# A change to a kernel

A Trainium2 kernel in raw Bass. Each change is traced through the code before it is run; then its result is given, and at the end why.

## The inputs

From the reference program:

~~~python
kernel_name = 'mk_gnn_resnorm_d4_gnn_r8_0a070f'
~~~

The reference program's inputs, by name, type and shape:

~~~text
x: float32 [1024, 512]
src: int32 [16384]
dst: int32 [16384]
L0_gnn_W: float32 [512, 512]
L0_gnn_b: float32 [512]
L0_gnn_diffusion_weights: float32 [4]
L1_gnn_W: float32 [512, 512]
L1_gnn_b: float32 [512]
L2_gnn_wc: float32 [512, 512]
L2_gnn_wn: float32 [512, 512]
L2_gnn_bias: float32 [512]
L3_gnn_Ws: float32 [8, 512, 64]
L3_gnn_Wb: float32 [8, 64]
L3_gnn_a_w: float32 [8, 128]
L3_gnn_a_b: float32 [8]
~~~

## The kernel

This version passes the check below. Parts that the changes do not touch are left out, as marked.

~~~python
from contextlib import ExitStack
import concourse.bass as bass
from concourse import mybir
from concourse.alu_op_type import AluOpType as ALU
F32 = mybir.dt.float32
F16 = mybir.dt.float16
BF16 = mybir.dt.bfloat16
I32 = mybir.dt.int32
ACT = mybir.ActivationFunctionType
AX = mybir.AxisListType.X
P = 128
N = 1024
D = 512
E = 16384
NT = N // P
KT = D // P
HALF = 512
H = 8
DH = D // H
STEPS = 3
EPS = 1e-5
SLOPE = 0.2
GROUP = 256
NG = E // GROUP
NC = GROUP // P
QC = 4
NQ = E // (QC * P)
WIN0 = 10
KEYS = NT * (NQ - 1 + WIN0)
# ... lines 30 to 36 stand in the diff
ASCALE = 1.0 / 32
EXACT = 2048.0
YW = 2 * (DH + 1)
OS = 9
# ... lines 41 to 52 stand in the diff
CZ, AHEAD = 4, 4
DENSE_BANK = (6, 7, 0, 1, 2, 3, 4, 5, 6, 7, 0, 1, 6, 7, 0, 1)
DENSE_BEFORE = {8: 0, 9: 1, 10: 2, 11: 3, 12: 8, 13: 9, 14: 10, 15: 11}
EARLY = 4
LAST_BANKS = ((0, 3), (3, 6), (6, NT))
def window(q):
    return q + WIN0
def build(nc, x, xT, src, dst, W0, b0, dw, W1T, b1, wc, wn, b2, W3, W3T, b3, b3T, aw, ab, out):
    with ExitStack() as ctx:
        def sb(name, shape, dt):
            return ctx.enter_context(nc.sbuf_tensor(name, shape, dt))
        def sem(name):
            return ctx.enter_context(nc.semaphore(name))
        ps = ctx.enter_context(nc.psum_tensor("ps", [P, NT, HALF], F32))
        c32 = sb("c32", [P, NT, N], F32)
        cst = sb("cst", [P, NT, N], F16)
        cts = sb("cts", [P, NT, N], F16)
        adj = sb("adj", [P, NT, N], F16)
# ... lines 71 to 73 left out
        xTs = sb("xTs", [P, 2, KT, N], F16)
        xT32 = xTs[:].rearrange("p v k n -> p (v k n)").bitcast(F32).rearrange("p (k n) -> p k n", k=KT)
        big = sb("big", [P, 4 * 2 * KT * D + 4 * NT * D], F16)
        WS = 4 * 2 * KT * D
        ws = big[:, 0:WS].rearrange("p (s v k n) -> p s v k n", s=4, v=2, k=KT)
        cur = big[:, WS:].rearrange("p (s v a b) -> p s v a b", s=2, v=2, a=NT)
        spare = cur[:, 1, 1].rearrange("p a b -> p (a b)").bitcast(F32)
        w0raw = cur[:, 1, 0].rearrange("p a b -> p (a b)").bitcast(F32).rearrange("p (k n) -> p k n", k=KT)
        stage = xTs[:].rearrange("p v k n -> p (v k n)").bitcast(F32).rearrange(
            "p (s k n) -> p s k n", s=2, k=KT)
# ... lines 84 to 86 left out
        w3t = wx[:, 0:KT, :]
        SLOT = {"W0": 0, "W1": 1, "wc": 2, "wn": 3, "W3": 0}
        c_left = adj
        ct_left = acc[:].rearrange("p a b -> p (a b)").bitcast(F16).rearrange("p (a n) -> p a n", a=NT)
        y0 = 2 * KT * D
# ... lines 92 to 96 left out
        uf = big[:, 0:2 * KT * D].bitcast(F32).rearrange("p (q n) -> p q n", q=2)
        OW = OS * (DH + 1)
        cfree = c32[:].rearrange("p a n -> p (a n)")
        dense_end = NT * H * (DH + 1)
        dense = cfree[:, 0:dense_end].rearrange("p (t h d) -> p t h d", t=NT, h=H)
        above = cfree[:, dense_end:dense_end + AHEAD * N // 2].bitcast(BF16).rearrange("p (b n) -> p b n", b=AHEAD)
        comb = cfree[:, dense_end + AHEAD * N // 2:dense_end + AHEAD * N // 2 + 2 * OW].rearrange(
            "p (q t d) -> p q t d", q=2, t=OS)
# ... lines 105 to 111 stand in the diff
        aflat = adj[:].rearrange("p a b -> p (a b)")
        h0 = QC * KEYS
        iota_rep = aflat[:, 0:h0].rearrange("p (k c) -> p k c", c=QC)
        hot_key = aflat[:, h0:h0 + RING * QC * KEYS].rearrange("p (r n) -> p r n", r=RING)
        tflat = cts[:].rearrange("p a b -> p (a b)")
# ... lines 117 to 120 left out
        tmp = cst[0:NG].rearrange("p a b -> p (a b)").bitcast(F32).rearrange("p (f e) -> p f e", e=GROUP)
        tmpi = cst[0:NG].rearrange("p a b -> p (a b)").bitcast(I32).rearrange("p (f e) -> p f e", e=GROUP)
        e_dst, e_src, i_hi, i_lo = (tmpi[:, i, :] for i in range(4))
        f_rel, f_neg, f_bad, f_lo, f_place, f_key, f_cell, f_far = (tmp[:, i, :] for i in range(4, 12))
        row_i = sb("row_i", [NG, 2], I32)
        width = sb("width", [NG, 1], F32)
        top = sb("top", [NG, 1], F32)
        base = sb("base", [NG, 1], F32)
        first_i = sb("first_i", [1, 3, NG], I32)
        zero = sb("zero", [P, 1], F32)
        early = sb("early", [P, 2 * NG * NC], F32)
        nslo = early[:, 0:NG * NC].rearrange("p (g c) -> p g c", c=NC)
        key16 = early[:, NG * NC:3 * NG * NC // 2].bitcast(F16).rearrange("p (g c) -> p g c", c=NC)
        lo16 = early[:, 3 * NG * NC // 2:2 * NG * NC].bitcast(F16).rearrange("p (g c) -> p g c", c=NC)
        far = spare[:, 3 * D:3 * D + NC * NG].rearrange("p (g c) -> p g c", c=NC)
# ... lines 136 to 152 left out
        st = sb("st", [P, 2, 6], F32)
        mv = sb("mv", [P, 2, 2], F32)
        std = sb("std", [P, NT], F32)
        rstd = sb("rstd", [P, NT], F32)
        nmr = sb("nmr", [P, NT], F32)
# ... lines 158 to 163 stand in the diff
        uT = vc[0:H * NT].rearrange("p a n -> p (a n)")
        wxh = xTs[:].rearrange("p v k n -> p (v k n)").bitcast(F32)[:, 0:2 * NT * (DH + 1)].rearrange(
            "p (q t d) -> p q t d", q=2, t=NT)
        rden = sb("rden", [P, 2, 4], F32)
        vb = sb("vb", [P, NT, H], F32)
# ... lines 169 to 174 left out
        ln16 = sb("ln16", [P, 1], F32)
# ... lines 176 to 194 left out
        S = Semaphores()
        def settle(pool):
            pool.wait_ge(S["const_ready"], 12)
# ... lines 198 to 201 left out
        def spread(t, q, n):
            return chunks(t, q).unsqueeze(1).broadcast_to([P, n, QC])
        def lo_by_act(q):
            return q > 1 and q % 3 != 1
        def h_bank(t):
# ... lines 207 to 213 stand in the diff
            return engine.value_load(flags[0:1, i:i + 1], min_val=0, max_val=1) > 0
        def bank16(t):
            return ps[:, t, :].bitcast(F16)
        block = ctx.enter_context(nc.Block())
        @block.sync
        def _(sp):
            sp.dma_start(e_dst, dst.rearrange("(g e) -> g e", e=GROUP)).then_inc(S["edges"], 16)
            sp.dma_start(e_src, src.rearrange("(g e) -> g e", e=GROUP)).then_inc(S["edges"], 16)
            sp.dma_start(first_i[:, 0, :], dst.rearrange("(a g e) -> a g e", a=1, e=GROUP)[:, :, 0],
                         allow_slow_non_contiguous=True).then_inc(S["edges"], 16)
            sp.dma_start(dwb[:], dw.rearrange("(a d) -> a d", a=1).broadcast_to([P, STEPS + 1])).then_inc(S["dw_in"], 16)
            sp.dma_start(xT32, xT.rearrange("(k p) n -> p k n", p=P)).then_inc(S["xT_in"], 16)
            sp.dma_start(w0raw, W0.rearrange("(k p) n -> p k n", p=P)).then_inc(S["w_in0"], 16)
            sp.dma_start(w3t, W3T.rearrange("(k p) n -> p k n", p=P)).then_inc(S["w_in5"], 16)
            sp.dma_start(xcur[:], x.rearrange("(t p) d -> p t d", p=P)).then_inc(S["x_in"], 16)
            sp.dma_start(b0w, b0.rearrange("(a d) -> a d", a=1).broadcast_to([P, D])).then_inc(S["small_in"], 16)
            for i, b in enumerate((b1, b2, b3)):
                sp.dma_start(bb[:, i, :], b.rearrange("(a d) -> a d", a=1).broadcast_to([P, D])).then_inc(S["small_in"], 16)
# ... lines 232 to 238 stand in the diff
                for u in range(2):
                    c0 = VCOL * u + q
                    sp.dma_start(flat[q * DH:(q + 1) * DH, c0:c0 + 3 * step + 1:step],
                                 aw.rearrange("(j q) (u p) -> q u p j", q=2, p=DH)[q, u],
                                 allow_slow_non_contiguous=True).then_inc(S["small_in"], 16)
            sp.wait_ge(S["h_done"], NT)
            for n, w in enumerate((W1T, wc, wn, W3)):
                if n >= 2:
                    sp.wait_ge(S["w_lo"], n - 1)
                sp.dma_start(stage[:, n % 2], w.rearrange("(k p) n -> p k n", p=P)).then_inc(S[f"w_in{n + 1}"], 16)
            sp.wait_ge(S["uT_in"], 1)
            sp.dma_start(u_rows.rearrange("h (t p) -> (h t) p", p=P), uT).then_inc(S["u_kept"], 16)
            sp.wait_ge(S["u_kept"], 16)
            sp.wait_ge(S["wx_done"], NT)
            for h in range(2):
                sp.dma_start(uf[:, h], u_rows[h:h + 1].broadcast_to([P, N])).then_inc(S[f"uf_in{h}"], 16)
            for t in range(NT):
                sp.wait_ge(S["out_odd" if t % 2 else "out_even"], t // 2 + 1)
                sp.dma_start(out.rearrange("(t p) d -> t p d", p=P)[t], xcur[:, t, :]).then_inc(S["out_done"], 16)
            sp.wait_ge(S["out_done"], 16 * NT)
        SMALL = 16 * 11
        @block.gpsimd
        def _(pool):
            pool.iota(row_i[:, 0:1], [[0, 1]], base=0, channel_multiplier=1).then_inc(S["cols"], 1)
            pool.iota(first_i[:, 1, :].rearrange("p (q two) -> p q two", two=2), [[-1, NQ], [0, 2]],
                      base=N - WIN0, channel_multiplier=0).then_inc(S["cols"], 1)
            pool.memset(zero[:], 0.0).then_inc(S["cols"], 1)
# ... lines 266 to 287 stand in the diff
            pool.tensor_tensor(f_cell, f_cell, f_far, ALU.add).then_inc(S["far_a"], 1)
            pool.wait_ge(S["far_a"], 3)
# ... lines 290 to 295 stand in the diff
            def weighted_bias(pos, t):
# ... lines 297 to 302 stand in the diff
            split_lo(2, "wc", stage[:, 1])
            pool.wait_ge(S["bias_in"], 1)
            for pos, t in enumerate(ORDER):
                weighted_bias(pos, t)
            split_lo(3, "wn", stage[:, 0])
            pool.wait_ge(S["acc_b"], NT)
            split_lo(4, "W3", stage[:, 1])
# ... lines 310 to 337 left out
        def _(act):
            def copy(o, i, scale=1.0, **kw):
                return act.activation(o, i, ACT.Copy, scale=scale, **kw)
            act.wait_ge(S["cols"], 3)
            part = c32[:, 0:ZERO_ACT, :].rearrange("p a n -> p (a n)")
            copy(part, zero[:].broadcast_to([P, ZERO_ACT * N])).then_inc(S["c32z"], 1)
            def split_hi(n, name, raw):
                act.wait_ge(S[f"w_in{n}"], 16)
                copy(raw, raw, WSCALE).then_inc(S["w64"], 1)
                act.wait_ge(S["w64"], n)
                copy(ws[:, SLOT[name], 0], raw).then_inc(S["w_hi"], 1)
            act.wait_ge(S["tr"], 1)
# ... lines 350 to 356 stand in the diff
                    act.wait_ge(S["lo_act"], i - 1)
                for c in range(QC):
                    act.activation(square[:, i % 2, c, :], iota_lo[:], ACT.Square,
                                   bias=chunks(nslo[:], mine[i])[:, c:c + 1]).then_inc(S["lo_square"], 1)
            def lo_hots(i):
# ... lines 362 to 367 left out
            def h_upper(t):
                act.wait_ge(S["h_done"], t + 1)
                copy(cur[:, 0, 0, t, :], ps[:, h_bank(t), :]).then_inc(S["h_hi"], 1)
                copy(acc[:, t, :], ps[:, h_bank(t), :], dwb[:, 0:1]).then_inc(S["acc0"], 1)
# ... lines 372 to 374 left out
            for i, q in enumerate(mine):
# ... lines 376 to 378 left out
                if mine[i - 1] <= FAR_QUAD < q:
                    act.wait_ge(S["tr"], 3)
                    copy(far, by_chunk(ps[:, 5, 0:E // P])).then_inc(S["far_in"], 1)
                if h_quad(tiles_up) + 2 <= q:
                    h_upper(tiles_up)
# ... lines 384 to 395 stand in the diff
                    split_hi(n, ("W1", "wc", "wn", "W3")[n - 1], stage[:, (n - 1) % 2])
                for pos, t in enumerate(ORDER):
                    act.wait_ge(S["step_done"], (k - 1) * NT + pos + 1)
                    copy(cur[:, k % 2, 0, t, :], ps[:, t, :], invdeg[:, t:t + 1]).then_inc(S["step_hi"], 1)
            def norm(layer, t, i):
                n = t + (layer * NT + 1)
                act.wait_ge(S["moments"], n)
                act.activation(std[:, bass.ds(t, 1)], mv[:, i, 1:2], ACT.Sqrt, bias=epsc[:]).then_inc(S["std_ready"], 1)
# ... lines 404 to 408 left out
            def xT_evict(layer, t, i):
                act.wait_ge(S["xT_done"], t + (layer * NT + 1))
                copy(xTs[:, :, :, bass.ds(t * P, P)].rearrange("p v k n -> p (v k) n"),
                     bank16(i).rearrange("p (a n) -> p a n", n=P)).then_inc(S["xT_in2"], 1)
            def z_hi(layer, t, i):
                if layer == 2:
                    act.wait_ge(S["uvc_done"], t + 1)
                    act.wait_ge(S["y_lo"], t + 1)
                    for e, f in enumerate((1.0, SLOPE)):
                        act.activation(yf[:, i, :, e, DH], ps[:, 2 + i, VCOL:VCOL + H], ACT.Exp, scale=f / WSCALE,
                                       bias=ln16[:]).then_inc(S["exp_in"], 1)
# ... lines 420 to 423 left out
                    copy(yh[:, t, 0], yf[:, i].rearrange("p h e d -> p h (e d)")).then_inc(S["y_hi"], 1)
                else:
                    act.wait_ge(S["z_done"], t + (layer * NT + 1))
                    copy(cur[:, 0, 0, t, :], ps[:, 4 + i, :], 1 / WSCALE).then_inc(S["z_hi"], 1)
            act.activation(std[:, 0:1], epsc[:], ACT.Sqrt).then_inc(S["warm"], 1)
            act.wait_ge(S["warm"], 1)
            for layer in range(3):
# ... lines 431 to 445 left out
                if layer == 2:
                    act.activation(std[:, 0:1], epsc[:], ACT.Exp).then_inc(S["warm"], 1)
# ... lines 448 to 459 left out
            act.sem_inc(S["e_ready"], 2)
            z_hi(2, NT - 1, 1)
            act.wait_ge(S["uT_done"], 1)
            copy(uT, ps[0:H * NT, 2, 0:P]).then_inc(S["uT_in"], 1)
            act.wait_ge(S["y_lo"], NT + 2)
            act.wait_ge(S["mode"], 1)
            with act.If(flag(act, 2)):
                def u_copy(h, q):
                    act.wait_ge(S["u_done"], h + 1)
                    copy(ub[:, q], ps[:, 0:4, :].rearrange("p (v a) n -> p v (a n)", v=2)).then_inc(S["ub_ready"], 1)
# ... lines 470 to 475 left out
                def o_evict(h):
                    act.wait_ge(S["p_free"], h * NT + (NT + 2))
                    act.wait_ge(S["back_done"], h + 2)
                    copy(oT, ps[0:DH + 1, 4:6, :].rearrange("p a n -> p (a n)")).then_inc(S["oT_in"], 1)
# ... lines 480 to 488 left out
                act.activation(std[:, 0:1], epsc[:], ACT.Sqrt).then_inc(S["warm"], 1)
                act.wait_ge(S["warm"], 3)
                act.wait_ge(S["mv8_in"], NT)
                act.activation(std[:], mv8[:, :, 1], ACT.Sqrt, bias=epsc[:]).then_inc(S["std8"], 1)
# ... lines 493 to 495 left out
            with act.Else():
                act.activation(std[:, 0:1], epsc[:], ACT.Sqrt).then_inc(S["warm"], 1)
                def dense_evict(i):
                    act.wait_ge(S["dense_done"], i + 1)
                    copy(dense[:, i // 2, i % 2 * 4:i % 2 * 4 + 4, :].rearrange("p h d -> p (h d)"),
                         ps[:, DENSE_BANK[i], 0:4 * (DH + 1)]).then_inc(S["dense_act"], 1)
                evicted = 0
                for h in range(H):
# ... lines 504 to 513 left out
                    if h + 2 < H:
                        act.wait_ge(S["above_in"], (h + 1) * NT)
                        act.dma_start(uf[:, h % 2], u_rows[h + 2:h + 3].broadcast_to([P, N])).then_inc(S[f"uf_in{h % 2}"], 16)
                act.wait_ge(S["warm"], 3)
                for b, (t0, t1) in enumerate(LAST_BANKS):
                    act.wait_ge(S["mv8_in"], t1)
                    act.activation(std[:, t0:t1], mv8[:, t0:t1, 1], ACT.Sqrt, bias=epsc[:]).then_inc(S["std8"], 1)
# ... lines 521 to 525 left out
        def _(pe):
            mm = pe.matmul
            def three(bank, lhs, rhs, start=True, stop=True):
                for k in range(KT):
                    for n in range(3):
                        ins = part(bank, lhs, rhs, k, n, start, stop)
                return ins
            def part(bank, lhs, rhs, k, n, start=True, stop=True):
                a, b = ((0, 0), (0, 1), (1, 0))[n]
                return mm(bank, lhs(k)[a], rhs(k)[b], start=start and k == 0 and n == 0,
                          stop=stop and k == KT - 1 and n == 2)
            def cols(buf, t):
                return lambda k: [buf[:, v, k, bass.ds(t * P, P)] for v in range(2)]
            def weight(name):
# ... lines 540 to 546 stand in the diff
            ins.then_inc(S["tr"], 1)
            pe.wait_ge(S["prep"], F_KEY_IN)
            for c in range(NC):
                ins = pe.transpose(ps[:, 3, c * NG:(c + 1) * NG], f_key[:, c * P:(c + 1) * P], id32[0:NG, 0:NG])
            ins.then_inc(S["tr"], 1)
            def h_part(t, k):
                if k == 0 and t == 2:
                    pe.wait_ge(S["far_in"], 2)
                if k == 0 and t >= 4:
                    pe.wait_ge(S["acc0"], t - 3)
                    pe.wait_ge(S["h_lo"], t - 3)
                bank = ps[:, h_bank(t), :]
                ins = mm(bank, xT32[:, k, t * P:(t + 1) * P], w0raw[:, k, :], start=k == 0, stop=k == KT - 1)
                if k == KT - 1:
                    ins.then_inc(S["h_done"], 1)
            def quad(q):
# ... lines 563 to 568 left out
                for w in (2 * q, 2 * q + 1):
                    pe.wait_ge(S["key_hot"], w + 1)
                    if w >= len(WINDOW_BANKS):
                        pe.wait_ge(S["win_free"], w - len(WINDOW_BANKS) + 1)
                    for c in (w % 2 * NC, w % 2 * NC + 1):
# ... lines 574 to 577 left out
                        ins = mm(ps[:, WINDOW_BANKS[w % 4], 0:n], left,
                                 hot_key[:, r, w % 2 * NC * n:(w % 2 + 1) * NC * n].rearrange("p (k c) -> p k c", c=NC)[:, :, c % NC],
                                 start=c % NC == 0, stop=c % NC == NC - 1)
                    ins.then_inc(S["win_done"], 1)
            def far_columns():
                pe.wait_ge(S["idx_far"], 2)
# ... lines 584 to 607 stand in the diff
                    pe.wait_ge(S["key_in"], 1)
                    pe.wait_ge(S["nslo_in"], 2)
                    pe.wait_ge(S["xT_in"], 16)
                    pe.wait_ge(S["w_in0"], 16)
                if q == FAR_QUAD:
# ... lines 613 to 620 stand in the diff
                pe.wait_ge(S["far_iota"], NT)
                pe.sem_inc(S["far_free"], 1)
                with pe.Fori(0, NT) as a:
                    for b in range(2):
                        mm(ps[:, b, :], sel[:, H, :], iota_n[0:H, 0:HALF], start=True, stop=False)
                    with pe.Fori(0, NC * NG) as e:
                        n = a * (NC * NG) + e
                        pe.wait_ge(S["far_hot"], n * 2 + 2)
                        for b in range(2):
                            ins = mm(ps[:, b, :], oh_lo, oh_far[:, b * HALF:(b + 1) * HALF], start=False, stop=False)
                        ins.then_inc(S["far_free"], 1)
                    for b in range(2):
# ... lines 633 to 641 stand in the diff
                    ins = pe.transpose(bank16(CT_BANKS[t % 3])[:, j * P:(j + 1) * P], cst[:, j, t * P:(t + 1) * P], id16[:])
                ins.then_inc(S["ct_done"], 1)
            ct_block(0)
            ct_block(1)
            pe.wait_ge(S["h_hi"], NT)
# ... lines 647 to 652 stand in the diff
                    ct_block(j + 3)
                for t in ORDER[0:OUTER]:
                    for v in range(2):
                        ins = mm(ps[:, t, :], adj[:, j, t * P:(t + 1) * P], cur[:, 0, v, j, :],
                                 start=j == 0 and v == 0, stop=j == NT - 1 and v == 1)
# ... lines 658 to 662 left out
            for t in ORDER[OUTER:NT]:
                for j in range(NT):
                    for v in range(2):
                        ins = mm(ps[:, t, :], adj[:, j, t * P:(t + 1) * P], cur[:, 0, v, j, :],
                                 start=j == 0 and v == 0, stop=j == NT - 1 and v == 1)
                ins.then_inc(S["step_done"], 1)
            for pos, t in enumerate(ORDER):
                pe.wait_ge(S["acc_r"], pos + 1)
                for n, j in enumerate(ORDER):
                    if pos == 0:
                        pe.wait_ge(S["step_lo"], n + 1)
                    for v in range(2):
                        ins = mm(ps[:, t, :], adj[:, j, t * P:(t + 1) * P], cur[:, 1, v, j, :],
                                 start=n == 0 and v == 0, stop=n == NT - 1 and v == 1)
                ins.then_inc(S["step_done"], 1)
            def transposes(layer, t, i):
                pe.wait_ge(S["x_lo"], t + (layer * NT + 1))
                for v in range(2):
                    for k in range(KT):
                        a = v * KT + k
                        ins = pe.transpose(bank16(i)[:, a * P:(a + 1) * P], cur[:, 1, v, t, k * P:(k + 1) * P], id16[:])
                ins.then_inc(S["xT_done"], 1)
            def step(t, first):
                for n, j in enumerate(ORDER):
                    if first:
                        pe.wait_ge(S["step_lo"], NT + n + 1)
                    for v in range(2):
                        ins = mm(ps[:, t, :], adj[:, j, bass.ds(t * P, P)], cur[:, 0, v, j, :],
# ... lines 691 to 695 left out
            pe.transpose(ps[0:1, 7, 320:320 + P], far_at[:, 1:2], id32[:]).then_inc(S["cnt_row"], 1)
# ... lines 697 to 721 left out
            def gather(layer, c16, left, done):
                pe.wait_ge(S["xT_in2"], (layer + 1) * NT)
                pe.wait_ge(S["y_ready"], (layer + 1) * NT)
                def tile(t, parts, first=False):
                    for c in parts:
                        for j in range(NT):
                            if first:
                                pe.wait_ge(S["z_lo"], layer * NT + j + 3)
                            for v in range(2):
                                ins = mm(ps[:, t, :], c[:, j, bass.ds(t * P, P)], cur[:, 0, v, j, :],
# ... lines 732 to 742 left out
                with pe.If(flag(pe, 1)):
                    if layer == 0:
                        pe.wait_ge(S["left_in"], NT)
                        with pe.Fori(0, NT) as t:
                            pe.wait_ge(S["left_t"], t + 1)
                            for j in range(NT):
                                ins = pe.transpose(bank16(7)[:, j * P:(j + 1) * P], c_left[:, j, bass.ds(t * P, P)], id16[:])
# ... lines 750 to 758 left out
            gather(0, cst, c_left, "gather1_done")
# ... lines 760 to 766 left out
            def products3(t, i):
# ... lines 768 to 770 left out
                three(ps[:, 2 + i, 0:VCOL + H], cols(xTs, t), lambda k: [wa[:, v, k, :] for v in range(2)]).then_inc(S["uvc_done"], 1)
            def scores_rows():
                pe.wait_ge(S["xT_in2"], 3 * NT)
                pe.wait_ge(S["y_ready"], 3 * NT)
                for half in range(2):
                    ins = three(ps[0:VCOL + H, 6 + half, :], lambda k: [wa[:, v, k, :] for v in range(2)],
# ... lines 777 to 779 left out
            def dense_part(i, j):
                t, half = i // HALVES, i % HALVES
                for v in range(2):
                    ins = mm(ps[:, DENSE_BANK[i], 0:4 * (DH + 1)], cst[:, j, t * P:(t + 1) * P],
# ... lines 784 to 787 left out
            def pad(bank):
                mm(ps[:, bank, 2 * YW:3 * YW], sel[:, H, :], sel[:, 0:2, 0:DH + 1], start=True, stop=True)
# ... lines 790 to 799 left out
            pe.transpose(ps[0:H * NT, 2, 0:P], uc[:].rearrange("p h t -> p (h t)"), id32[:]).then_inc(S["uT_done"], 1)
            pe.wait_ge(S["lim_in"], 1)
            pe.transpose(ps[0:1, 3, P:2 * P], lim[:, 0:1], id32[:]).then_inc(S["lim_done"], 1)
# ... lines 803 to 807 left out
            with pe.If(flag(pe, 2)):
# ... lines 809 to 811 left out
                for j in range(NT):
                    ins = pe.transpose(ps[:, 0, j * H:(j + 1) * H], wrow[:, j * P:(j + 1) * P], id32[0:H, 0:H])
                ins.then_inc(S["w_done"], 1)
                with pe.Fori(0, H) as h:
                    pe.wait_ge(S["most_ready"], h + 1)
                    for t in range(NT):
                        ins = pe.transpose(ps[:, 2 + t // 4, t % 4 * P:(t % 4 + 1) * P], most[:, t * P:(t + 1) * P], id32[:])
                    ins.then_inc(S["most_done"], 1)
                pe.wait_ge(S["most_in"], H)
                for t in range(NT):
                    ins = pe.transpose(ps[0:H, t // 4, t % 4 * P:(t % 4 + 1) * P], mcol[:, t, :], id32[:])
                ins.then_inc(S["m_done"], 1)
                pe.wait_ge(S["m_in"], 1)
                for j in range(NT):
                    ins = pe.transpose(ps[:, 0, j * H:(j + 1) * H], vrow[:, j * P:(j + 1) * P], id32[0:H, 0:H])
                ins.then_inc(S["v_done"], 1)
                def u_spread(h):
                    for a in range(4):
                        for v in range(2):
                            ins = mm(ps[:, a, :], sel[:, h, :], us[:, v, a // 2, a % 2 * HALF:(a % 2 + 1) * HALF],
                                     start=v == 0, stop=v == 1)
                    ins.then_inc(S["u_done"], 1)
                def back(h):
                    pe.wait_ge(S["oT_in"], h + 1)
                    pe.wait_ge(S["back_free"], h + 1)
                    for t in range(NT):
                        ins = pe.transpose(ps[:, 6 + t // 4, t % 4 * (DH + 1):(t % 4 + 1) * (DH + 1)],
                                           oT[:, t * P:(t + 1) * P], id32[0:DH + 1, 0:DH + 1])
# ... lines 840 to 844 left out
                with pe.Fori(0, H // 2) as hp:
                    for q in range(2):
                        h = hp * 2 + q
                        pe.wait_ge(S["wxh_ready"], h + 1)
                        for j in range(NT):
                            pe.wait_ge(S["p_ready"], h * NT + (j + 3))
                            for half in range(2):
                                ins = mm(ps[0:DH + 1, 4 + half, :], wxh[:, q, j, :], PR[:, j % 2, half * HALF:(half + 1) * HALF],
# ... lines 853 to 858 left out
            with pe.Else():
# ... lines 860 to 867 left out
                def head(h):
# ... lines 869 to 873 left out
                    elif h == 1:
# ... lines 875 to 878 left out
                    for t in range(NT):
                        o = ps[:, 2 + 3 * q + t // 3, t % 3 * YW:(t % 3 + 1) * YW]
                        for j in range(NT):
                            for v in range(2):
                                ins = mm(o, cz[h % CZ][:, j, t * P:(t + 1) * P], yh[:, j, v, h, :],
# ... lines 884 to 889 left out
        def _(dve):
            stt, ts, tt = dve.scalar_tensor_tensor, dve.tensor_scalar, dve.tensor_tensor
            dve.sem_inc(S["p_ready"], 2)
            dve.sem_inc(S["back_free"], 1)
            dve.sem_inc(S["z_lo"], 2)
            dve.sem_inc(S["alpha_in"], 2)
            dve.sem_inc(S["wx_in"], 2)
            dve.sem_inc(S["left_t"], 1)
            dve.sem_inc(S["y_lo"], 2)
            dve.sem_inc(S["nv_in"], 2)
            dve.sem_inc(S["exp_in"], 4)
            dve.sem_inc(S["most_free"], 1)
            links = [0]
            def link(ins):
                links[0] += 1
                ins.then_inc(S["link"], 1)
                dve.wait_ge(S["link"], links[0])
            dve.wait_ge(S["cols"], 2)
# ... lines 908 to 913 stand in the diff
            ts(i_lo, e_src, P - 1, None, ALU.bitwise_and).then_inc(S["prep"], 1)
            ts(i_hi, e_src, 7, None, ALU.arith_shift_right).then_inc(S["prep"], 1)
            dve.wait_ge(S["prep"], BASE_IN)
            ts(f_rel, e_dst, base[:], None, ALU.subtract).then_inc(S["prep"], 1)
            dve.wait_ge(S["prep"], LO_IN)
# ... lines 919 to 925 left out
            dve.wait_ge(S["prep"], BAD_IN)
            dve.wait_ge(S["prep"], PLACE_IN)
            stt(f_key, f_bad, 4096.0, f_place, ALU.mult, ALU.add).then_inc(S["prep"], 1)
            dve.tensor_reduce(far_at[0:NG, 0:1], f_bad, AX, ALU.max).then_inc(S["idx_far"], 1)
# ... lines 930 to 936 stand in the diff
                if q >= RING:
                    dve.wait_ge(S["win_done"], 2 * (q - RING) + 2)
                for w in range(2):
                    tt(hot_key[:, q % RING, w * NC * n:(w + 1) * NC * n].rearrange("p (k c) -> p k c", c=NC), iota_rep[:, 0:n, 0:NC],
# ... lines 941 to 946 left out
            def first_column(w):
                m = window(w // 2)
                return dve.value_load(first_i[0:1, 2, w:w + 1], min_val=0, max_val=N - m)
            def add_window(w, first):
                m = window(w // 2)
                dve.wait_ge(S["win_done"], w + 1)
                if w:
                    dve.wait_ge(S["win_free"], w)
                cells = c32[:, :, bass.ds(first, m)]
                tt(cells, cells, ps[:, WINDOW_BANKS[w % 4], 0:NT * m].rearrange("p (a w) -> p a w", w=m),
                   ALU.add).then_inc(S["win_free"], 1)
            def h_lower(t):
                dve.wait_ge(S["acc0"], t + 1)
                tt(cur[:, 0, 1, t, :], ps[:, h_bank(t), :], cur[:, 0, 0, t, :], ALU.subtract).then_inc(S["h_lo"], 1)
            key_hots(0)
            dve.wait_ge(S["nslo_in"], 1)
            lo_hots(0)
            key_hots(1)
            lo_hots(1)
            key_hots(2)
# ... lines 967 to 981 stand in the diff
                    dve.wait_ge(S["tr"], 3)
                    link(dve.tensor_reduce(f_flag[:, 0:1], ps[0:1, 4, 0:NG], AX, ALU.max))
                    dve.tensor_copy(flags[:, 0:1], f_flag[:, 0:1]).then_inc(S["far_in"], 1)
                if q == FAR_QUAD + 4:
# ... lines 986 to 993 stand in the diff
                cols_s = nslo[:].rearrange("p g c -> p (g c)")
                cols_f = far.rearrange("p g c -> p (g c)")
                CHUNKS = NC * NG
                with dve.Fori(0, NT) as a:
                    with dve.Fori(0, CHUNKS) as e:
                        n = a * CHUNKS + e
                        dve.wait_ge(S["far_free"], n + 1)
                        ts(oh_far, iota_n, cols_f[:, bass.ds(e, 1)], None, ALU.is_equal).then_inc(S["far_hot"], 1)
                        ts(oh_lo, iota_lo[:], cols_s[:, bass.ds(e, 1)], 0.0, ALU.add, ALU.is_equal).then_inc(S["far_hot"], 1)
                    dve.wait_ge(S["far_done"], a + 1)
# ... lines 1004 to 1014 stand in the diff
                    accum_out=deg[:, t:t + 1]).then_inc(S["adj_sum"], 1)
                dve.wait_ge(S["adj_sum"], t + 1)
                diag = adj[:, t, t * P:(t + 1) * P]
                tt(diag, diag, id16[:], ALU.add).then_inc(S["adj_ready"], 1)
            link(ts(deg[:], deg[:], 1.0, 1.0, ALU.add, ALU.max))
            dve.reciprocal(invdeg[:], deg[:]).then_inc(S["inv_r"], 1)
            dve.wait_ge(S["wa_done"], 1)
            link(ts(abT[:], ps[:, 2, 0:256].rearrange("p (k c) -> p k c", c=64)[:, :, 0:VCOL + H], WSCALE, None, ALU.mult))
            link(dve.tensor_copy(wa[:, 0], abT[:]))
            tt(wa[:, 1], abT[:], wa[:, 0], ALU.subtract).then_inc(S["wa_lo"], 1)
# ... lines 1025 to 1027 left out
            dve.wait_ge(S["small_in"], SMALL)
# ... lines 1029 to 1069 left out
            for k in range(1, STEPS):
                if k == 2:
                    link(dve.tensor_reduce(cnt[:], c32[:], AX, ALU.add))
# ... lines 1073 to 1077 left out
                for pos, t in enumerate(ORDER):
# ... lines 1079 to 1102 left out
            with dve.If(flag(dve, 1)):
                dve.wait_ge(S["y_ready"], NT)
                with dve.Fori(0, NT) as t:
                    tt(c_left[:, t, :], c32[:, t, :], cst[:, t, :], ALU.subtract).then_inc(S["left_in"], 1)
# ... lines 1107 to 1124 left out
            def wx_evict(t, i):
# ... lines 1126 to 1130 left out
                ts(vb[:, t, :], ps[:, 2 + i, VCOL:VCOL + H], BIG / WSCALE, None, ALU.mult).then_inc(S["nv_in"], 1)
                dve.wait_ge(S["wx_in"], t + 3)
                tt(yf[:, i, :, :, 0:DH], wx[:, t, :].rearrange("p (h d) -> p h d", h=H).unsqueeze(2).broadcast_to([P, H, 2, DH]),
                   yf[:, i, :, :, DH:DH + 1].broadcast_to([P, H, 2, DH]), ALU.mult).then_inc(S["y_ready3"], 1)
# ... lines 1135 to 1164 left out
            with dve.If(flag(dve, 2)):
# ... lines 1166 to 1175 left out
                glink(ts(vrow, uv[VCOL:VCOL + H], 1 / WSCALE, None, ALU.mult))
# ... lines 1177 to 1181 left out
                with dve.Fori(0, H) as h:
                    dve.wait_ge(S["most_free"], h + 1)
                    dve.memset(most, 0.0).then_inc(S["most_a"], 1)
                    for j in range(NT):
                        dve.wait_ge(S["most_a"], h * (2 * NT + 1) + (2 * j + 1))
                        ts(seen, c32[:, j, :], 1.0, wcol[:, bass.ds(j * H + h, 1)], ALU.min, ALU.mult).then_inc(S["most_a"], 1)
# ... lines 1188 to 1190 left out
                    dve.sem_inc(S["most_ready"], 1)
# ... lines 1192 to 1195 left out
                    dve.sem_inc(S["most_free"], 1)
# ... lines 1197 to 1207 left out
                for i, f in enumerate((1 - SLOPE, SLOPE)):
# ... lines 1209 to 1217 left out
                def weights(h, j):
# ... lines 1219 to 1221 left out
                    stt(PR[:, j % 2, :], EX[:, j % 2, :], 2.0, c32[:, j, :], ALU.min, ALU.mult).then_inc(S["p_ready"], 1)
                def head_out(h):
# ... lines 1224 to 1229 left out
                    tt(att.rearrange("p (a b) d -> p a b d", a=2), o[:, :, :, 0:DH],
                       rden[:].unsqueeze(3).broadcast_to([P, 2, 4, DH]), ALU.mult).then_inc(S["back_free"], 1)
# ... lines 1232 to 1260 left out
            with dve.Else():
                links[0] = before_branch
                def mask(h, j):
# ... lines 1264 to 1267 left out
                    tt(cz[h % CZ][:, j, :], above[:, n % AHEAD, :], cst[:, j, :], ALU.min).then_inc(S["cz_ready"], 1)
# ... lines 1269 to 1272 left out
                def combine(h):
# ... lines 1274 to 1280 left out
                    tt(c, o[:, :, :, 0:DH + 1], qh.unsqueeze(3).broadcast_to([P, 3, 3, DH + 1]),
# ... lines 1282 to 1292 left out
                    part = comb[:, q, 0:NT, 0:DH]
                    tt(part, part, rdf[:, q, 0:NT].unsqueeze(2).broadcast_to([P, NT, DH]), ALU.mult).then_inc(S["att_in"], 1)
                    dve.wait_ge(S["att_in"], 2 * h + 1)
                    xs = xcur[:, :, h * DH:(h + 1) * DH]
                    tt(xs, xs, part, ALU.add).then_inc(S["att_in"], 1)
                def last_part(b):
# ... lines 1299 to 1304 left out
                    link(tt(c, o[:, :, 0:DH + 1], qc[:, h, t0:t1].unsqueeze(2).broadcast_to([P, n, DH + 1]), ALU.mult))
# ... lines 1306 to 1309 left out
                    part = c[:, :, 0:DH]
                    link(tt(part, part, rdf[:, q, t0:t1].unsqueeze(2).broadcast_to([P, n, DH]), ALU.mult))
                    xs = xcur[:, t0:t1, h * DH:(h + 1) * DH]
                    link(tt(xs, xs, part, ALU.add))
# ... lines 1314 to 1354 left out
def kernel(**inputs):
# ... lines 1356 to 1359 left out
    laid = {
# ... lines 1361 to 1366 left out
        "b3": g["L3_gnn_Wb"].reshape(D), "b3T": g["L3_gnn_Wb"].reshape(KT, P).T, "aw": g["L3_gnn_a_w"], "ab": g["L3_gnn_a_b"],
# ... lines 1368 to 1376 left out
~~~

## The check

Each version is built for the chip and then run in the instruction-level simulator with its race detector on. The run must end, and the outputs must be finite and agree with the reference within bounds. A version can fail by a data race, a semaphore race, a deadlock, NaN or inf, wrong values, a read of memory that it has not written, or a refusal by the build. The simulator fills memory that was never written with NaN and refuses most reads of bytes that still belong to an earlier tile.

## Change 1, to the kernel above

~~~diff
--- before.py
+++ after.py
@@ -30,7 +30,9 @@
 RING = 5
 LOOK = 3
 H_FROM = 4
-ZERO_ACT = 5
+H_TO = 31
+ZERO_ACT = 6
+CAST_COLS = ((0, 256), (256, 512), (512, 1024))
 CT_BANKS = (0, 1, 5)
 WINDOW_BANKS = (0, 1, 6, 7)
 WSCALE = 64.0
@@ -41,12 +43,12 @@
 VMAX, WXMAX = 3.5, 120.0
 QMAX, QMIN = 8e6, 1e-30
 LN16 = 2.772588722239781
-CA = 3
+CA = 2
 HT = NT // 2 - 1
 VCOL = 32
 ORDER = (6, 7, 3, 4, 2, 5, 0, 1)
 OUTER = 4
-FAR_QUAD, VECTOR_QUAD = 4, 28
+FAR_QUAD = 4
 BASE_IN, LO_IN, HI_IN, REL_IN, F_LO_IN, NEG_IN, PLACE_IN, BAD_IN, F_KEY_IN = range(3, 12)
 BIG = 2.0 ** 40
 HALVES = H // 4
@@ -105,7 +107,6 @@
         iota_lo = sb("iota_lo", [P, P], F16)
         id32 = sb("id32", [P, P], F32)
         id16 = sb("id16", [P, P], F16)
-        ones16 = sb("ones16", [P, P], F16)
         sel = sb("sel", [H, H + 1, P], F16)
         epsc = sb("epsc", [P, 1], F32)
         cflat = cst[:].rearrange("p a b -> p (a b)")
@@ -158,6 +159,8 @@
         abT = sb("abT", [P, KT, VCOL + H], F32)
         wa = sb("wa", [P, 2, KT, VCOL + H], F16)
         wbc = sb("wbc", [P, KT], F32)
+        wba = sb("wba", [P, KT, H], F32)
+        one = sb("one", [P, 1], F32)
         abc = sb("abc", [H, 1], F32)
         crow = sb("crow", [H, 3], F32)
         vc = sb("vc", [P, 2, NT * H], F32)
@@ -207,7 +210,9 @@
             return 2 + t % 4
         def h_parts(q):
             n = NT * KT
-            return range((q - H_FROM) * n // (NQ - H_FROM), (q + 1 - H_FROM) * n // (NQ - H_FROM)) if q >= H_FROM else ()
+            return range((q - H_FROM) * n // (H_TO - H_FROM), (q + 1 - H_FROM) * n // (H_TO - H_FROM)) if H_FROM <= q < H_TO else ()
+        def chunk_of(t):
+            return next(i for i, (c0, c1) in enumerate(CAST_COLS) if c0 <= t * P < c1)
         def h_quad(t):
             return min(q for q in range(NQ) if KT * t + KT - 1 in h_parts(q))
         def flag(engine, i):
@@ -232,7 +237,7 @@
             sp.dma_start(wbc[:], b3T).then_inc(S["small_in"], 16)
             sp.dma_start(abb[:], ab.rearrange("(a h) -> a h", a=1).broadcast_to([P, H])).then_inc(S["small_in"], 16)
             sp.dma_start(abc[:], ab.rearrange("(h a) -> h a", a=1)).then_inc(S["small_in"], 16)
-            sp.wait_ge(S["const_ready"], 9)
+            sp.wait_ge(S["const_ready"], 5)
             step = VCOL + H + 2
             flat = abT[:].rearrange("p k c -> p (k c)")
             for q in range(2):
@@ -266,22 +271,14 @@
             pool.iota(iota_rep, [[1, KEYS], [0, QC]], base=0, channel_multiplier=0,
                       allow_small_or_imprecise_dtypes=True).then_inc(S["const_ready"], 1)
             pool.memset(id32[:], 0.0).then_inc(S["const_ready"], 1)
-            pool.memset(id16[:], 0.0).then_inc(S["const_ready"], 1)
-            pool.memset(sel[:], 0.0).then_inc(S["const_ready"], 1)
-            pool.memset(ones16[:], 1.0).then_inc(S["const_ready"], 1)
-            pool.memset(epsc[:], EPS).then_inc(S["const_ready"], 1)
-            pool.memset(ln16[:], LN16).then_inc(S["const_ready"], 1)
-            pool.memset(abT[:], 0.0).then_inc(S["const_ready"], 1)
             pool.iota(iota_lo[:], [[1, P]], base=0, channel_multiplier=0,
                       allow_small_or_imprecise_dtypes=True).then_inc(S["const_ready"], 1)
-            pool.wait_ge(S["const_ready"], 9)
-            for ident in (id32, id16):
-                pool.affine_select(out=ident[:], in_=ident[:], compare_op=ALU.not_equal, fill=1.0, base=0,
-                                   pattern=[[-1, P]], channel_multiplier=1).then_inc(S["const_ready"], 1)
-            pool.affine_select(out=sel[:], in_=sel[:], compare_op=ALU.not_equal, fill=1.0, base=0,
-                               pattern=[[-1, H + 1], [0, P]], channel_multiplier=1).then_inc(S["const_ready"], 1)
-            pool.memset(c32[:, ZERO_ACT:NT, :], 0.0).then_inc(S["c32z"], 1)
+            pool.wait_ge(S["const_ready"], 2)
+            pool.affine_select(out=id32[:], in_=id32[:], compare_op=ALU.not_equal, fill=1.0, base=0,
+                               pattern=[[-1, P]], channel_multiplier=1).then_inc(S["const_ready"], 1)
             pool.wait_ge(S["prep"], F_KEY_IN)
+            pool.memset(abT[:], 0.0).then_inc(S["const_ready"], 1)
+            pool.memset(one[:], 1.0).then_inc(S["const_ready"], 1)
             pool.tensor_scalar(f_cell, i_hi, float(N), 1.0, ALU.mult, ALU.add).then_inc(S["far_a"], 1)
             pool.tensor_copy(f_far, e_dst).then_inc(S["far_a"], 1)
             pool.wait_ge(S["far_a"], 2)
@@ -290,6 +287,15 @@
             pool.tensor_tensor(f_far, f_cell, f_bad, ALU.mult).then_inc(S["far_a"], 1)
             pool.wait_ge(S["far_a"], 4)
             pool.tensor_scalar(f_far, f_far, -1.0, None, ALU.add).then_inc(S["idx_far"], 1)
+            pool.memset(id16[:], 0.0).then_inc(S["const_ready"], 1)
+            pool.memset(sel[:], 0.0).then_inc(S["const_ready"], 1)
+            pool.memset(epsc[:], EPS).then_inc(S["const_ready"], 1)
+            pool.memset(ln16[:], LN16).then_inc(S["const_ready"], 1)
+            pool.wait_ge(S["const_ready"], 10)
+            pool.affine_select(out=id16[:], in_=id16[:], compare_op=ALU.not_equal, fill=1.0, base=0,
+                               pattern=[[-1, P]], channel_multiplier=1).then_inc(S["const_ready"], 1)
+            pool.affine_select(out=sel[:], in_=sel[:], compare_op=ALU.not_equal, fill=1.0, base=0,
+                               pattern=[[-1, H + 1], [0, P]], channel_multiplier=1).then_inc(S["const_ready"], 1)
             def split_lo(n, name, raw):
                 pool.wait_ge(S["w_hi"], n)
                 pool.tensor_tensor(ws[:, SLOT[name], 1], raw, ws[:, SLOT[name], 0], ALU.subtract).then_inc(S["w_lo"], 1)
@@ -297,6 +303,9 @@
                 pool.wait_ge(S["acc_r"], pos + 1)
                 pool.tensor_tensor(acc[:, t, :], acc[:, t, :], b0w, ALU.add).then_inc(S["acc_b"], 1)
             pool.wait_ge(S["small_in"], SMALL)
+            pool.tensor_tensor(wba[:], abT[:, :, 0:H], abT[:, :, VCOL:VCOL + H], ALU.add).then_inc(S["wba_a"], 1)
+            pool.wait_ge(S["wba_a"], 1)
+            pool.tensor_tensor(wba[:], wba[:], wbc[:].unsqueeze(2).broadcast_to([P, KT, H]), ALU.mult).then_inc(S["wba_in"], 1)
             pool.wait_ge(S["wsum_in"], 1)
             pool.tensor_scalar(b0w, b0w, wsum[:], None, ALU.mult).then_inc(S["bias_in"], 1)
             split_lo(1, "W1", stage[:, 0])
@@ -350,7 +359,7 @@
             copy(lo16[:], by_chunk(ps[:, 2, 0:E // P])).then_inc(S["nslo_in"], 1)
             copy(nslo[:], by_chunk(ps[:, 2, 0:E // P]), -1.0).then_inc(S["nslo_in"], 1)
             act.wait_ge(S["nslo_in"], 2)
-            act.wait_ge(S["const_ready"], 12)
+            act.wait_ge(S["const_ready"], 4)
             mine = [q for q in range(NQ) if lo_by_act(q)]
             def distances(i):
                 if i >= 2:
@@ -384,12 +393,16 @@
                     tiles_up += 1
             for t in range(tiles_up, NT):
                 h_upper(t)
-            act.wait_ge(S["counted"], 1)
-            for j in range(CA):
-                copy(cst[:, j, :], c32[:, j, :]).then_inc(S["cst_ready"], 1)
+            act.wait_ge(S["win_free"], NG)
+            for c0, c1 in CAST_COLS[0:2]:
+                copy(cst[:, 0:CA, c0:c1], c32[:, 0:CA, c0:c1]).then_inc(S["cst_act"], 1)
             for t in range(NT):
                 act.wait_ge(S["ct_done"], t + 1)
                 copy(cts[:, t, :], bank16(CT_BANKS[t % 3])).then_inc(S["cts_ready"], 1)
+                if t == 0:
+                    c0, c1 = CAST_COLS[2]
+                    copy(cst[:, 0:CA, c0:c1], c32[:, 0:CA, c0:c1]).then_inc(S["cst_act"], 1)
+            act.wait_ge(S["const_ready"], 12)
             act.wait_ge(S["inv_r"], 1)
             for k in range(1, STEPS):
                 for n in (2 * k - 1, 2 * k):
@@ -540,7 +553,7 @@
                 return lambda k: [ws[:, SLOT[name], v, k, :] for v in range(2)]
             pe.sem_inc(S["p_free"], 2)
             pe.sem_inc(S["back_done"], 2)
-            pe.wait_ge(S["const_ready"], 12)
+            pe.wait_ge(S["const_ready"], 4)
             pe.wait_ge(S["prep"], F_LO_IN)
             for c in range(NC):
                 ins = pe.transpose(ps[:, 2, c * NG:(c + 1) * NG], f_lo[:, c * P:(c + 1) * P], id32[0:NG, 0:NG])
@@ -584,24 +597,21 @@
                 for c in range(NC):
                     pe.transpose(ps[:, 5, c * NG:(c + 1) * NG], f_far[:, c * P:(c + 1) * P], id32[0:NG, 0:NG])
                 pe.transpose(ps[0:1, 4, 0:NG], far_at[0:NG, 0:1], id32[0:NG, 0:NG]).then_inc(S["tr"], 1)
-            def attention_vectors():
-                pe.wait_ge(S["w_in5"], 16)
-                pe.wait_ge(S["small_in"], SMALL)
-                pe.wait_ge(S["h_lo"], 5)
-                pe.wait_ge(S["acc0"], 5)
-                for k in range(KT):
+            def attention_columns(ks):
+                for k in ks:
                     for j in range(KT):
-                        mm(ps[:, 2, k * 64:k * 64 + VCOL + H], w3t[:, j, k * P:(k + 1) * P], abT[:, j, :],
-                           start=j == 0, stop=j == KT - 1)
-                for v in range(2):
-                    for j in range(KT):
-                        ins = mm(ps[0:H, 2, 256:257], abT[:, j, VCOL * v:VCOL * v + H], wbc[:, j:j + 1],
-                                 start=v == 0 and j == 0, stop=v == 1 and j == KT - 1)
-                for v in range(2):
-                    for j in range(KT):
-                        ins = mm(ps[:, 2, 264:264 + H], wbc[:, j:j + 1].broadcast_to([P, P]), abT[:, j, VCOL * v:VCOL * v + H],
-                                 start=v == 0 and j == 0, stop=v == 1 and j == KT - 1)
-                ins.then_inc(S["wa_done"], 1)
+                        ins = mm(ps[:, 2, k * 64:k * 64 + VCOL + H], w3t[:, j, k * P:(k + 1) * P], abT[:, j, :],
+                                 start=j == 0, stop=j == KT - 1)
+                return ins
+            def attention_bias():
+                pe.wait_ge(S["wba_in"], 1)
+                pe.wait_ge(S["const_ready"], 6)
+                for j in range(KT):
+                    mm(ps[0:H, 2, 256:257], wba[:, j, :], one[:], start=j == 0, stop=j == KT - 1)
+                for j in range(KT):
+                    ins = mm(ps[:, 2, 264:264 + H], one[:].broadcast_to([P, P]), wba[:, j, :],
+                             start=j == 0, stop=j == KT - 1)
+                return ins
             for q in range(NQ):
                 quad(q)
                 if q == H_FROM:
@@ -613,8 +623,11 @@
                     far_columns()
                 for n in h_parts(q):
                     h_part(n // KT, n % KT)
-                if q == VECTOR_QUAD:
-                    attention_vectors()
+            pe.wait_ge(S["w_in5"], 16)
+            pe.wait_ge(S["small_in"], SMALL)
+            pe.wait_ge(S["h_lo"], 5)
+            pe.wait_ge(S["acc0"], 5)
+            attention_columns(range(KT))
             pe.wait_ge(S["far_in"], 2)
             with pe.If(flag(pe, 0)):
                 pe.wait_ge(S["win_free"], NG)
@@ -633,9 +646,12 @@
                         ins = mm(ps[:, b, :], sel[:, H, :], iota_n[0:H, 0:HALF], start=False, stop=True)
                     ins.then_inc(S["far_done"], 1)
                     pe.wait_ge(S["far_added"], a * 2 + 2)
-            pe.wait_ge(S["cst_ready"], NT)
+                pe.wait_ge(S["far_cast"], NT)
             pe.wait_ge(S["win_free"], NG)
+            pe.wait_ge(S["const_ready"], 12)
             def ct_block(t):
+                pe.wait_ge(S["cst_act"], chunk_of(t) + 1)
+                pe.wait_ge(S["cst_dve"], chunk_of(t) + 1)
                 if t >= 3:
                     pe.wait_ge(S["cts_ready"], t - 2)
                 for j in range(NT):
@@ -647,6 +663,7 @@
             pe.wait_ge(S["acc0"], NT)
             pe.wait_ge(S["h_lo"], NT)
             ct_block(2)
+            attention_bias().then_inc(S["wa_done"], 1)
             for j in range(NT):
                 pe.wait_ge(S["adj_ready"], j + 1)
                 if j + 3 < NT:
@@ -908,6 +925,7 @@
             link(ts(row_i[:, 1:2], row_i[:, 0:1], 1, None, ALU.arith_shift_right))
             ts(width[:], row_i[:, 1:2], float(WIN0), None, ALU.add).then_inc(S["prep"], 1)
             ts(top[:], row_i[:, 1:2], -1.0, float(N - WIN0), ALU.mult, ALU.add).then_inc(S["prep"], 1)
+            dve.memset(c32[:, ZERO_ACT:NT, :], 0.0).then_inc(S["c32z"], 1)
             dve.wait_ge(S["edges"], 48)
             dve.wait_ge(S["prep"], 2)
             ts(base[:], e_dst[:, 0:1], top[:], None, ALU.min).then_inc(S["prep"], 1)
@@ -930,7 +948,7 @@
             tt(first_i[:, 2, :], first_i[:, 0, :], first_i[:, 1, :], ALU.min).then_inc(S["first_in"], 1)
             dve.wait_ge(S["tr"], 2)
             dve.tensor_copy(key16[:], by_chunk(ps[:, 3, 0:E // P])).then_inc(S["key_in"], 1)
-            dve.wait_ge(S["const_ready"], 12)
+            dve.wait_ge(S["const_ready"], 4)
             dve.wait_ge(S["key_in"], 1)
             def key_hots(q):
                 n = NT * window(q)
@@ -967,15 +985,18 @@
             dve.wait_ge(S["c32z"], 2)
             dve.wait_ge(S["first_in"], 1)
             tiles_low = 0
+            first = [first_column(0), first_column(1)]
             for q in range(NQ):
-                first = [first_column(2 * q), first_column(2 * q + 1)]
                 add_window(2 * q, first[0])
                 if q + LOOK < NQ:
                     key_hots(q + LOOK)
-                add_window(2 * q + 1, first[1])
+                second = first[1]
+                if q + 1 < NQ:
+                    first = [first_column(2 * q + 2), first_column(2 * q + 3)]
+                add_window(2 * q + 1, second)
                 if q + LOOK < NQ and not lo_by_act(q + LOOK):
                     lo_hots(q + LOOK)
-                elif h_quad(tiles_low) + 4 <= q:
+                elif tiles_low < NT and h_quad(tiles_low) + (4 if q < NQ - 2 else 3) <= q:
                     h_lower(tiles_low)
                     tiles_low += 1
                 if q == FAR_QUAD + 2:
@@ -986,8 +1007,15 @@
                     dve.wait_ge(S["dw_in"], 16)
                     dve.tensor_reduce(wsum[:], dwb[:], AX, ALU.add).then_inc(S["wsum_in"], 1)
             dve.wait_ge(S["win_free"], NG)
+            for n, (c0, c1) in enumerate(CAST_COLS):
+                dve.tensor_copy(cst[:, CA:NT, c0:c1], c32[:, CA:NT, c0:c1]).then_inc(S["cst_dve"], 1)
+                if n == 0:
+                    for t in range(tiles_low, NT):
+                        h_lower(t)
             dve.wait_ge(S["far_in"], 2)
             with dve.If(flag(dve, 0)):
+                dve.wait_ge(S["cst_dve"], len(CAST_COLS))
+                dve.wait_ge(S["cst_act"], len(CAST_COLS) - 1)
                 for a in range(NT):
                     ts(iota_n[:, a * P:(a + 1) * P], iota_lo[:], float(a * P), None, ALU.add).then_inc(S["far_iota"], 1)
                 dve.wait_ge(S["far_iota"], NT)
@@ -1004,11 +1032,10 @@
                     ts(far, far, -float(N), None, ALU.add).then_inc(S["far_added"], 1)
                     tt(c32[:, a, :], c32[:, a, :], ps[:, 0:2, :].rearrange("p a n -> p (a n)"), ALU.add).then_inc(S["far_added"], 1)
                     dve.wait_ge(S["far_added"], a * 2 + 2)
-            dve.sem_inc(S["counted"], 1)
-            for j in range(CA, NT):
-                dve.tensor_copy(cst[:, j, :], c32[:, j, :]).then_inc(S["cst_ready"], 1)
-            for t in range(tiles_low, NT):
-                h_lower(t)
+                for j in range(NT):
+                    dve.tensor_copy(cst[:, j, :], c32[:, j, :]).then_inc(S["far_cast"], 1)
+                dve.wait_ge(S["far_cast"], NT)
+            dve.wait_ge(S["const_ready"], 12)
             for t in range(NT):
                 dve.wait_ge(S["cts_ready"], t + 1)
                 stt(adj[:, t, :], cst[:, t, :], -1.0, cts[:, t, :], ALU.mult, ALU.is_lt,
~~~

### Trace

1. Hunks in order.
- Constants: `H_TO = 31`, `ZERO_ACT` 5 to 6, `CAST_COLS` of three column ranges, `CA` 3 to 2, `VECTOR_QUAD` gone.
- `ones16` dropped; `wba` and `one` added. `h_parts` now ends at quad 30; `chunk_of` is new.
- SP waits `const_ready` 5 instead of 9.
- Pool: constants reordered, the zeroing of `c32` removed, and `wba` built with `wba_a` and `wba_in`.
- ACT: waits `const_ready` 4 early and 12 later. The cast into `cst[:, 0:CA]` is split in three on `cst_act`, with the third after the first `cts` copy.
- PE: `const_ready` 4; attention split into `attention_columns` and `attention_bias`, bank 2. `ct_block` waits `cst_act` and `cst_dve`.
- DVE: zeroes `c32[:, 6:8]`, loads window starts one quad ahead, casts `cst[:, 2:8]` in three parts on `cst_dve`, and recasts in the far branch on `far_cast`.

2. Do the `const_ready` numbers match the new Pool order? The increments are `iota_rep` 1, `id32` memset 2, `iota_lo` 3, `id32` select 4, `abT` 5, `one` 6, `id16` 7, `sel` 8, `epsc` 9, `ln16` 10, `id16` select 11, `sel` select 12. Each Pool core takes its share in order, so counts name instructions in issue order. Value 4 covers `id32`, `iota_lo` and `iota_rep`; 5 covers `abT` for SP's scatter into `flat`; 6 covers `one`. The Pool wait of 2 covers the `id32` memset before its select, and the wait of 10 covers `id16` and `sel`. The counts agree.

3. Does Pool's wait for `prep` F_KEY_IN before `abT` make a cycle? DVE raises `prep` from `edges`, which SP issues at the top, before its wait of 5. The printed PE `const_ready` wait before the first transposes is 4, reached ahead of the Pool wait. There is no cycle.

4. Is `c32` zeroed in full? ACT covers 0:6 and DVE `dve.memset(c32[:, ZERO_ACT:NT, :], 0.0)` covers 6:8. Each adds 1 to `c32z`, so `dve.wait_ge(S["c32z"], 2)` still closes it.

5. Can the compressed `h_parts` block PE? There are 32 parts over 27 quads. Tile 4's first part, n=16, falls at q=18 and needs `h_lo` and `acc0` of 1. `h_quad(0)` is 7, so DVE may lower tile 0 from q=11. Tile 5 starts at q=21 and needs 2; `h_quad(1)` is 10, lowered from 14. Tile 7 starts at q=28 and needs 4; `h_quad(3)` is 17, lowered from 21. DVE skips only quads with q%3==1, and those with q+3 in range. ACT's `h_upper` runs from `h_quad + 2` on. No block here. Leftover tiles are lowered after the first DVE cast, before PE's wait of `h_lo` NT.

6. Attention on bank 2. Tiles 0 and 4 use bank 2, and PE waits `h_lo` 5 and `acc0` 5 before the columns, so both readers are done. Accumulation groups in that bank run one after another, each closed before the next, so the bank-wide clearing of bits the Trainium skill describes under "PSUM — Partial Sum Buffer" harms none. `attention_bias` waits `wba_in` and `const_ready` 6. `wba` is written from `abT` after `small_in` SMALL, and `wa_done` now follows everything DVE reads there. `wba` is [P, 4, 8] and `one` [P, 1], legal fp32 SBUF operands for the products.

7. The early casts overwrite `tmp`, which lives in `cst` on 64 partitions. Could a transpose of `f_far` still read it? ACT and DVE both wait `win_free` NG, which needs `win_done` of quad 31, issued on PE after `far_columns` at quad 4. Matmuls and transposes on PE complete in program order, so those reads have ended.

8. Now the third ACT cast. In the ACT loop, t=0 issues `copy(cts[:, t, :], bank16(CT_BANKS[t % 3])).then_inc(S["cts_ready"], 1)`, and after it `copy(cst[:, 0:CA, c0:c1], c32[:, 0:CA, c0:c1]).then_inc(S["cst_act"], 1)` with columns 512:1024. So `cts_ready` reaches 1 before `cst[:, 0:2, 512:1024]` has been written.

Which readers of those columns exist? PE's `ct_block(t)` for t of 4 and up waits `cst_act` 3, since `chunk_of(4)` is 2. `ct_block(0)` reads only columns 0:128 and waits 1. PE is guarded.

9. The other reader is DVE: `dve.wait_ge(S["cts_ready"], t + 1)` and then `stt(adj[:, t, :], cst[:, t, :], -1.0, cts[:, t, :], ...)`. The operand `cst[:, t, :]` spans all 1024 columns.
- t=0: the wait is 1, met by the copy in front of the third cast. The read covers `cst[:, 0, 512:1024]`, which ACT is about to write.
- t=1: the wait is 2, raised by an ACT instruction behind the third cast on a strict FIFO, so row 1 is ordered.
- t=4 and t=7: DVE wrote those rows itself; each is behind the ACT cast too.

Is there another wait on DVE ahead of t=0? `cst_act` appears on DVE only inside `dve.If(flag(dve, 0))`, and there with 2, which is the first two casts. Outside stand `win_free` NG, `acc0` 8 in the leftover `h_lower` (raised by ACT's `h_upper`, ahead of its casts), `far_in` 2 and `const_ready` 12. `const_ready` comes from Pool and says nothing about ACT's cast. `far_in` was raised much earlier. Hence no printed wait orders the ACT write before the DVE read.

10. Could program structure order them otherwise? The removed code had PE wait `cst_ready` NT before any `ct_block`, so `cts_ready` 1 implied the whole of `cst`. That implication is gone with the block, because `ct_block(0)` now needs only `cst_act` 1. ACT and DVE are separate queues. ACT's copy of 2 x 512 elements starts about when DVE's wait opens, and DVE may stream row 0 past column 512 either way. Without the write, columns 512:1024 of row 0 hold old `tmp` values on the first 64 partitions.

11. The far branch: PE uses `sel[:, H, :]` before its `const_ready` 12, with no other printed wait on the `sel` select. That matters only if the far flag is set. `far_cast` writes all of `cst` before PE proceeds to `ct_block(0)`, so ACT's third cast comes after it.

12. Weighing: the read of `cst[:, 0, 512:1024]` by DVE at t=0 against ACT's third cast is unordered on every run, whether or not the far flag is set. Values may or may not survive timing, but the race detector needs only the missing order. The `sel` read is conditional and ranks below. The forecast is a data race on `cst` between ScalarE and VectorE.

Verdict before the run: it fails with a data race (chance of passing: 4 in 100).

### Result

The version failed with a data race.

~~~text
RaceCondition: Single-core race (core 0)
READ(cst) without proper synchronization with prior op WRITE(cst) which is Activation instruction #124, but this READ is only synchronized with Activation instructions through #123.
Prior Instruction I-550 : ACT Activation out=[dt.float16@cst_set+512:[[8192, 128], [1024, 2], [1, 512]]] in=[dt.float32@c32_set+512:[[8192, 128], [1024, 2], [1, 512]], 0, 1, 0] func=ActivationFunctionType.Copy  update:S[cst_act]++1
Current Instruction I-7315 : DVE TensorScalarPtr wait:S[cts_ready]>=1 out=[dt.float16@adj_set:[[8192, 128], [1, 1024]], dt.float32@deg_set:[[8, 128], [1, 1]]] in=[dt.float16@cst_set:[[8192, 128], [1, 1024]], -1, dt.float16@cts_set:[[8192, 128], [1, 1024]]] op0=AluOpType.mult reverse0=False op1=AluOpType.is_lt reverse1=False apply_transpose=False is_tensor_scalar_addr=False is_scalar_tensor_tensor=True is_tensor_tensor_scan=False negate_second_output=False  update:S[adj_sum]++1
~~~

## Trying a fix

Steps 8 to 10 found this fault. Write I-550, Activation #124, is the third cast into `cst[:, 0:CA, 512:1024]`; DVE read I-7315 waits only `cts_ready` 1, reaching #123. It needs `cst_act` 3 on DVE. Step 11's `sel` read has the same missing order: PE's `const_ready` 12 must precede the branch.

~~~diff
--- before.py
+++ after.py
@@ -630,4 +630,5 @@
             attention_columns(range(KT))
             pe.wait_ge(S["far_in"], 2)
+            pe.wait_ge(S["const_ready"], 12)
             with pe.If(flag(pe, 0)):
                 pe.wait_ge(S["win_free"], NG)
@@ -649,5 +650,4 @@
                 pe.wait_ge(S["far_cast"], NT)
             pe.wait_ge(S["win_free"], NG)
-            pe.wait_ge(S["const_ready"], 12)
             def ct_block(t):
                 pe.wait_ge(S["cst_act"], chunk_of(t) + 1)
@@ -1037,4 +1037,5 @@
                 dve.wait_ge(S["far_cast"], NT)
             dve.wait_ge(S["const_ready"], 12)
+            dve.wait_ge(S["cst_act"], len(CAST_COLS))
             for t in range(NT):
                 dve.wait_ge(S["cts_ready"], t + 1)
~~~

Only the three ACT casts raise `cst_act`, so a count of 3 orders all of them before DVE's first full-row read. No cycle arises: the third cast needs `ct_done` 1, and `ct_block(0)` needs no `adj_ready`. Pool reaches `const_ready` 12 without waiting for PE's branch, so the moved wait opens too. The remaining risk is a second fault behind the first, in the new attention order or in left-out lines. Chance of passing: 85 in 100.

The patched version passed the check.

The run confirms the `cst_act` order; the patched version was not run on a chip. The patch cures the race and keeps the chunked casts, giving up any overlap of the third ACT cast with DVE's row-0 compare, which needed that order. PE's moved `const_ready` 12 wait puts the `sel` select ahead of the far branch, but no run tested it alone, and nothing printed shows that the far flag was set.

## Why change 1 failed

The deciding rule is the Trainium skill's: engines run in parallel and order only through semaphores, so an increment covers nothing that its engine issues later. Before the change the same `stt` and wait were safe, because PE waited `cst_ready` NT before any `ct_block`, so `cts_ready` implied the whole cast. A chip would be exposed too: DVE could read stale bytes in row 0 (not run).

The trace in hindsight. The forecast was right. Steps 8 and 9 decided it, and step 10 found the removed wait that used to give the order. The counts in steps 2 and 5 recompute: `const_ready` reaches 12 with the `sel` select, and tile 4's first part, n=16, falls at q=18. The doubt in step 11, PE reading `sel[:, H, :]` in the far branch ahead of its `const_ready` 12 wait, is not settled by either run's message. The patched version moves that wait ahead of the branch, which supplies the order by the printed code; it matters only if the far flag is set. Step 3 rested on printed waits, with some of DVE's `prep` lines left out.

To carry over. When a whole-buffer wait is split into per-chunk waits, and one chunk's write moves behind the increment a reader uses, list every reader of the full row and check that each is ordered after the last chunk, by a wait on that chunk or by a wait on something ordered after it. Here the transposes were guarded, row 1 was ordered through `cts_ready` 2, and the DVE compare of row 0 was not ordered.
